# A change to a kernel

A Trainium2 kernel in raw Bass. Each change is traced through the code before it is run; then its result is given, and at the end why.

## The inputs

From the reference program:

~~~python
kernel_name = 'mk_adaln_d2_jaxref_r8_ab4df4'
~~~

The reference program's inputs, by name, type and shape:

~~~text
L0_attn_x: float32 [4, 1024, 128]
L0_attn_Wi: float32 [512, 128]
L0_attn_conv_w: float32 [256, 1, 4]
L0_attn_conv_b: float32 [256]
L0_attn_Wx: float32 [96, 256]
L0_attn_Wdt: float32 [256, 64]
L0_attn_bdt: float32 [256]
L0_attn_A_log: float32 [256, 16]
L0_attn_Dp: float32 [256]
L0_attn_Wo: float32 [128, 256]
L0_ffn_router_w: float32 [8, 128]
L0_ffn_w_gate: float32 [8, 256, 128]
L0_ffn_w_up: float32 [8, 256, 128]
L0_ffn_w_down: float32 [8, 128, 256]
L0_c: float32 [4, 128]
L0_wmod: float32 [128, 768]
L1_attn_W_in: float32 [128, 772]
L1_attn_conv_w: float32 [512, 4]
L1_attn_conv_b: float32 [512]
L1_attn_dt_bias: float32 [4]
L1_attn_A_log: float32 [4]
L1_attn_D: float32 [4]
L1_attn_rms_w: float32 [256]
L1_attn_W_out: float32 [256, 128]
L1_attn_ln_g: float32 [128]
L1_attn_ln_b: float32 [128]
L1_ffn_gate_w: float32 [8, 128]
L1_ffn_gate_b: float32 [8]
L1_ffn_expert_bias: float32 [8]
L1_ffn_w1: float32 [8, 128, 512]
L1_ffn_b1: float32 [8, 512]
L1_ffn_w2: float32 [8, 512, 128]
L1_ffn_b2: float32 [8, 128]
L1_c: float32 [4, 128]
L1_wmod: float32 [128, 768]
~~~

## The kernel

This version passes the check below. Parts that the changes do not touch are left out, as marked.

~~~python
from contextlib import ExitStack
import concourse.bass as bass
from concourse import mybir
ALU = mybir.AluOpType
ACT = mybir.ActivationFunctionType
F32 = mybir.dt.float32
BF16 = mybir.dt.bfloat16
F16 = mybir.dt.float16
AX = mybir.AxisListType.X
P = 128
NBATCH = 4
SEQ = 1024
TOKENS = NBATCH * SEQ
TILES = TOKENS // P
BT = SEQ // P
COL = 512
# ... lines 17 to 26 left out
NE = 8
# ... lines 28 to 31 left out
CHOICES = (2, 1)
WAVES = 2
WAVE_TILES = TILES // WAVES
WAVE_SLOTS = WAVE_TILES + NE - 1
SLOTS = (CHOICES[0] * TILES + NE, WAVES * WAVE_SLOTS)
# ... lines 37 to 43 left out
def mamba(nc, a, m):
    UNITS = 2 * N0
    TOTAL = NBATCH * UNITS
    BS, CS, BUS, HS, DS, XS = 4, 5, 7, 6, 5, 3
    LEAD = 3
# ... lines 49 to 73 left out
    ROWS, STORE_ROWS, LOAD_ROWS, WEIGH_OUT, FIRST_MOD, LAYER1 = 3, 11, 13, 18, 3, 8
# ... lines 75 to 121 left out
    with ExitStack() as ctx:
        sb = lambda name, shape, dt=F32: ctx.enter_context(nc.sbuf_tensor("ma_" + name, shape, dt))
        sem = lambda name: m.kept.enter_context(nc.semaphore("ma_" + name))
# ... lines 125 to 144 left out
        first_x, mod_loaded, taps_loaded, x_loaded, rest_loaded = (
            sem(n) for n in "first_x mod_loaded taps_loaded x_loaded rest_loaded".split())
        mod_done, prep, act_prep, pool_prep, xn_done, rows_moved = (
            sem(n) for n in "mod_done prep act_prep pool_prep xn_done rows_moved".split())
        (piece_done, piece_read, silu_done, z_silu_done, soft_step, ln_done, delta_done, u_done, stored, bu_done,
         decay_done, scan_done, product_done, pool_product_done, acc_done, yg_done, out_done, x_done, wo_done,
         counted, chain, var_log, rstd_done, shift_done, hat_done, logits_done, logits_read, act_carry,
         pool_carry) = (
            sem(n) for n in ("piece_done piece_read silu_done z_silu_done soft_step ln_done delta_done u_done stored "
# ... lines 154 to 156 left out
        loaded_b = [sem(f"loaded_b{i}") for i in range(BS)]
        loaded_c = [sem(f"loaded_c{i}") for i in range(CS)]
# ... lines 159 to 182 left out
        def _(sp):
# ... lines 184 to 198 left out
            def load_c(g):
# ... lines 200 to 205 left out
                sp.dma_start(row_c[g % CS][:], rows[b][2 * n + 1, col(c)].partition_broadcast(P)
                             ).then_inc(loaded_c[g % CS], 16)
# ... lines 208 to 627 left out
        def _(pool):
# ... lines 629 to 639 left out
            def times_c(g):
                n = g % N0
                pool.wait_ge(loaded_c[g % CS], 16 * (g // CS + 1))
# ... lines 643 to 647 left out
                pool.tensor_tensor(hs[:], hs[:], both(row_c[g % CS]), ALU.mult).then_inc(pool_product_done, 1)
# ... lines 649 to 669 left out
            def prepare_small():
                pool.wait_ge(rest_loaded, 16 * 10)
                pool.tensor_scalar(m.count128[:], m.count[:, 0:TILES], float(P), None, ALU.mult).then_inc(pool_prep, 1)
# ... lines 673 to 699 left out
        def _(dve):
# ... lines 701 to 718 left out
            def times_c(g, j):
# ... lines 720 to 725 left out
                dve.wait_ge(loaded_c[g % CS], 16 * (g // CS + 1))
                dve.tensor_tensor(h[g % HS][:, j, :], decay[s % DS][:], row_c[g % CS][:], ALU.mult).then_inc(product_done, 1)
# ... lines 728 to 750 left out
            def settle():
                dve.wait_ge(prep, preps[0])
# ... lines 753 to 820 left out
            for b in range(NBATCH):
                more = b + 1 < NBATCH
                for s in range(UNITS):
# ... lines 824 to 830 left out
                    for c in range(NCOL):
                        of = b - c
# ... lines 833 to 856 left out
def route(nc, a, m, layer):
    choices = CHOICES[layer]
    slots = SLOTS[layer]
# ... lines 860 to 862 left out
    MARK = 8
# ... lines 864 to 866 left out
    with ExitStack() as ctx:
        sb = lambda name, shape, dt=F32: ctx.enter_context(nc.sbuf_tensor(tag + name, shape, dt))
        sem = lambda name: m.kept.enter_context(nc.semaphore(tag + name))
        ahead_ps = ctx.enter_context(nc.psum_tensor(tag + "ahead_ps", [P, TILES * NE], F32))
        total_ps = ctx.enter_context(nc.psum_tensor(tag + "total_ps", [P, TILES * NE], F32))
        R = [P, TILES, NE]
# ... lines 873 to 884 left out
        take_ps = ctx.enter_context(nc.psum_tensor(tag + "take_ps", [P, slots], F32))
# ... lines 886 to 891 left out
        step, chosen_done, counted, marked, taken, split, spot_step = (
# ... lines 893 to 895 left out
        if layer == 0:
# ... lines 897 to 899 left out
            raw_loaded = sem("raw_loaded")
# ... lines 901 to 903 left out
            moment_step, root_step, hat_done, act_hat_done, turned, written, lg_done, back_done, back_read = (
                sem(n) for n in "moment_step root_step hat_done act_hat_done turned written lg_done back_done "
# ... lines 906 to 908 left out
        def _(pe):
            if layer == 0:
                for r in range(2):
# ... lines 912 to 914 left out
                    tr.then_inc(turned, 1)
# ... lines 916 to 941 left out
        def _(act):
            if layer == 0:
# ... lines 944 to 951 left out
                for r in range(2):
                    act.wait_ge(turned, r + 1)
# ... lines 954 to 969 left out
        def _(dve):
            steps = m.route_steps
            def step_of(ins):
                steps[0] += 1
                ins.then_inc(step, 1)
            def settle():
                dve.wait_ge(step, steps[0])
# ... lines 977 to 1021 left out
            ahead = ahead_ps[:].rearrange("p (t e) -> p t e", t=TILES)
# ... lines 1023 to 1038 left out
            where = m.where[:, 0:choices, :]
# ... lines 1040 to 1047 left out
            for k in range(choices):
                for g in range(TILES // MARK):
                    T = slice(g * MARK, (g + 1) * MARK)
                    of = k * (TILES // MARK) + g
                    before = marks + own_marks(of)
                    A, B = [P, MARK, P], [P, MARK, slots]
                    dve.tensor_tensor(in_slot[:, k, T, :], m.counth[:, 0:slots].unsqueeze(1).broadcast_to(B),
                                      slot[:, k, T].unsqueeze(2).broadcast_to(B), ALU.is_equal).then_inc(marked, 1)
                    if of not in by_act:
                        dve.tensor_tensor(at_spot[:, k, T, :], m.counth[:].unsqueeze(1).broadcast_to(A),
                                          spot[:, k, T].unsqueeze(2).broadcast_to(A), ALU.is_equal).then_inc(marked, 1)
# ... lines 1059 to 1094 left out
def sorted_experts(nc, m, layer):
    slots = SLOTS[layer]
    FB = (F0 if layer == 0 else F1) // P
    UP = 2 * F0 if layer == 0 else F1
    width = WIDTH[layer]
    GROUP, READ = 4, 8
    ROWS, AHEAD, WS, HS = 8, 4, 7, 3
    tag = f"s{layer}_"
    with ExitStack() as ctx:
        sb = lambda name, shape, dt=F32: ctx.enter_context(nc.sbuf_tensor(tag + name, shape, dt))
        sem = lambda name: m.sems["so_" + name]
        base = layer * SLOTS[0]
        ps = lambda name: [ctx.enter_context(nc.psum_tensor(f"{tag}{name}{i}", [P, COL], F32)) for i in range(2)]
# ... lines 1108 to 1114 left out
        copied, turned, turn_read, up_done, act_done, ht_done, out_done, out_read = (
            sem(n) for n in "copied turned turn_read up_done act_done ht_done out_done out_read".split())
        fetched = [sem(f"fetched{i}") for i in range(ROWS)]
        stored = [sem(f"stored{i}") for i in range(2)]
        block = ctx.enter_context(nc.Block())
        @block.gpsimd
        def _(pool):
            pool.wait_ge(m.rows_stored, 16 * NBATCH * (layer + 1))
            for s in range(slots):
                if s >= AHEAD:
                    pool.wait_ge(turned, base + s - AHEAD + 1)
                pool.indirect_dma_start(rows[s % ROWS][:], None, m.xs[layer], bass.IndirectOffsetOnAxis(
                    ap=m.take[:, s:s + 1], axis=0)).then_inc(fetched[s % ROWS], 16)
        @block.tensor
        def _(pe):
            def turn(s):
                pe.wait_ge(fetched[s % ROWS], 16 * ((base + s) // ROWS + 1))
                if s >= 2:
                    pe.wait_ge(turn_read, base + s - 1)
                pe.transpose(xt_ps[s % 2][:, 0:P], rows[s % ROWS][:], m.ident[:]).then_inc(turned, 1)
            def widen(s):
                pe.wait_ge(copied, base + s + 1)
                pe.wait_ge(turn_read, base + s + 1)
                if s >= 2:
                    pe.wait_ge(ht_done, base + s - 1)
# ... lines 1140 to 1143 left out
            def narrow(s):
                pe.wait_ge(ht_done, base + s + 1)
                if s >= 2:
                    pe.wait_ge(out_read, base + s - 1)
# ... lines 1148 to 1151 left out
            for i in range(slots + 3):
                if i < slots:
                    turn(i)
                if 1 <= i < slots + 1:
# ... lines 1156 to 1159 left out
        def _(act):
            def read_turned(s):
                act.wait_ge(turned, base + s + 1)
                if s >= 2:
                    act.wait_ge(up_done, base + s - 1)
                act.activation(xt[s % 2][:], xt_ps[s % 2][:, 0:P], ACT.Copy).then_inc(turn_read, 1)
            def activate(s):
                act.wait_ge(up_done, base + s + 1)
                if layer == 0:
                    if s >= 2:
                        act.wait_ge(ht_done, base + s - 1)
                    act.activation(act_g[s % 2][:], up_ps[s % 2][:, 0:F0], ACT.Silu).then_inc(act_done, 1)
                else:
                    if s >= HS:
                        act.wait_ge(out_done, base + s - HS + 1)
# ... lines 1175 to 1178 left out
            for i in range(slots + 1):
                if i < slots:
# ... lines 1181 to 1184 left out
        def _(dve):
            registers = [dve.alloc_register(f"{tag}owner{i}") for i in range(READ)]
            def copy_weights(s):
                if s % READ == 0:
                    dve.load(registers, m.owner[0:1, s:s + READ])
                if s >= WS:
                    dve.wait_ge(out_read, base + s - WS + 1)
                expert = dve.snap(registers[s % READ], min_val=0, max_val=NE - 1)
                dve.tensor_copy(w[s % WS][:], m.w[layer][:, bass.ds(expert, 1), :].rearrange("p o f -> p (o f)")
                                ).then_inc(copied, 1)
            def multiply(s):
                dve.wait_ge(act_done, base + s + 1)
                if s >= HS:
                    dve.wait_ge(out_done, base + s - HS + 1)
                dve.tensor_tensor(ht[s % HS][:], up_ps[s % 2][:, F0:2 * F0], act_g[s % 2][:], ALU.mult
                                  ).then_inc(ht_done, 1)
            def read_out(s):
                g, t = s // GROUP, s % GROUP
                if t == 0 and g >= 2:
                    dve.wait_ge(stored[g % 2], 16 * (base // (2 * GROUP) + g // 2))
                dve.wait_ge(out_done, base + s + 1)
                dst = outs[g % 2][:, t, :]
                if layer == 0:
                    dve.tensor_copy(dst, out_ps[s % 2][:, 0:P]).then_inc(out_read, 1)
                else:
                    dve.wait_ge(copied, base + s + 1)
                    dve.tensor_tensor(dst, out_ps[s % 2][:, 0:P], w[s % WS][:, 2 * F1 + FB:2 * F1 + FB + P], ALU.add
                                      ).then_inc(out_read, 1)
            copy_weights(0)
            copy_weights(1)
            for i in range(slots + 4):
                if layer == 0 and 1 <= i < slots + 1:
# ... lines 1217 to 1219 left out
                if i + 2 < slots:
                    copy_weights(i + 2)
        @block.sync
        def _(sp):
            for g in range(slots // GROUP):
                sp.wait_ge(out_read, base + (g + 1) * GROUP)
                sp.dma_start(m.ys[layer][g * GROUP * P:(g + 1) * GROUP * P, :].rearrange("(q p) d -> p q d", p=P),
                             outs[g % 2][:]).then_inc(stored[g % 2], 16)
            for r in range(2):
                sp.wait_ge(stored[r], 16 * ((base + slots) // (2 * GROUP)))
def middle(nc, a, m):
# ... lines 1231 to 1233 left out
    GROUP, GROUPS, FETCH = 4, 2, 4
    CONV = (2, 3)
    GATHERS = (2, 2, 2, 2, 2, 2, 2, 2)
    FIRST_GATHERS = (0, 0, 2, 2, 3, 3, 3, 3)
    SILU = 6
    CS, AHEAD = 3, 4
# ... lines 1240 to 1246 stand in the diff
        out = []
        if s == 0 and valid(b - 2):
            out += [("n11", b - 2, 0), ("n11", b - 2, 1)]
        if s == 5 and valid(b + 2):
# ... lines 1251 to 1286 left out
    updates = lambda T: T // BT * UPDATES + min(T % BT, UPDATES)
    upfreed = lambda T: T // BT * UPDATES + max(T % BT - 1, 0)
    states = lambda T: T // BT * UPDATES + max(T % BT, 1) - 1
    with ExitStack() as ctx:
        sb = lambda name, shape, dt=F32: ctx.enter_context(nc.sbuf_tensor("mi_" + name, shape, dt))
        two = lambda name, shape: [sb(f"{name}{i}", shape) for i in range(2)]
        sem = lambda name: m.kept.enter_context(nc.semaphore("mi_" + name))
# ... lines 1294 to 1298 left out
        ahead_ps, total_ps = list_ps[:, 0:WAVE_TILES * NE], list_ps[:, P:P + WAVE_TILES * NE]
        take_ps, last_lg_ps = list_ps[:, 2 * P:2 * P + WAVE_SLOTS], list_ps[:, 3 * P:3 * P + BT * NE]
# ... lines 1301 to 1318 left out
        WS, HS, ROWS, AHEAD_ROWS, READ, FB = 7, 3, 8, 4, 8, F1 // P
# ... lines 1320 to 1327 left out
        at_spot = overlay("at_spot", [P, WAVE_TILES, P], F16, at)
        in_slot = overlay("in_slot", [P, WAVE_TILES, WAVE_SLOTS], F16, at + 2 * WAVE_TILES * P)
        at += 2 * WAVE_TILES * P + 1024
        val, upto, spot_place = (overlay(n, [P, WAVE_TILES, NE], F32, at + i * 4 * WAVE_TILES * NE)
                                 for i, n in enumerate(("val", "upto", "spot_place")))
        assert at + 3 * 4 * WAVE_TILES * NE <= nc.sbuf_base
        at = (nc.sbuf_base + 31) // 32 * 32
        raw1 = sb("raw1", [P, PAD + SEQ])
        sum_rows = [overlay(f"sum_rows{i}", [P, GROUP, P], F32, at + i * 4 * COL) for i in range(2)]
        at = (nc.sbuf_base + 31) // 32 * 32
        outs = two("outs", [P, BT, P])
        expert_outs = [overlay(f"expert_outs{i}", [P, GROUP, P], F32, at + i * 4 * COL) for i in range(2)]
        xbc, sz, raw = [xbc0, xbc1], [sz0, sz1], [raw0, raw1]
        sum_rows += two("sum_rows_", [P, GROUP, P])
        rows_in = [sb(f"rows_in{i}", [P, P]) for i in range(ROWS)]
        xt = two("xt", [P, P])
        chosen = sb("chosen", [P, WAVE_TILES, NE], BF16)
        picked, past = sb("picked", [P, WAVE_TILES, NE]), sb("past", [P, NE, WAVE_TILES])
        first, spots, spot_below = (sb(n, [P, WAVE_TILES]) for n in ("first", "spots", "spot_below"))
# ... lines 1347 to 1352 stand in the diff
        yv, yq = two("yv", [P, HALVES, P]), two("yq", [P, HALVES, P])
        DT = [P, BT, HEADS]
        dt, dA, cum, elast, dtl = (two(n, DT) for n in ("dt", "dA", "cum", "elast", "dtl"))
        dtv, dte, lt = (sb(n, DT) for n in ("dtv", "dte", "lt"))
        cs = [sb(f"cs{i}", H4) for i in range(CS)]
        row_sb = sb("row_sb", [BT * HEADS, P])
        rows = [nc.dram_tensor(f"cs_rows{b}", (BT * HEADS, P), F32).ap() for b in range(NBATCH)]
# ... lines 1360 to 1364 left out
        R = [P, TILES, NE]
        keep, below, ex = (c[:].rearrange("p h l -> p (h l)")[:, 0:TILES * NE].rearrange("p (t e) -> p t e", t=TILES) for c in cs)
        total = sb("total", [P, TILES])
        names = ("piece_done piece_read silu_done conv_step combined small hats_done n10_var n10_rstd n10_xn "
                 "ln_var ln_rstd ln_shift ln_applied n11_var n11_rstd n11_xn added "
                 "dt_done dtv_done dt_step soft_done dA_done sums_done cum_done exps_done dtl_done "
                 "g_done gm_done row_read row_stored cdec_done rel_done dec_done tr_done xdt_done xdd_done bt_done cts_done m_done "
                 "st_done s_done y_done yd_done yg_done yq_done sq_done o_done rms_var rms_rstd rms_done lg_done lg_read "
                 "x_done below_done ex_done").split()
        (piece_done, piece_read, silu_done, conv_step, combined, small, hats_done, n10_var, n10_rstd, n10_xn,
         ln_var, ln_rstd, ln_shift, ln_applied, n11_var, n11_rstd, n11_xn, added,
         dt_done, dtv_done, dt_step, soft_done, dA_done, sums_done, cum_done, exps_done, dtl_done,
         g_done, gm_done, row_read, row_stored, cdec_done, rel_done, dec_done, tr_done, xdt_done, xdd_done, bt_done, cts_done, m_done,
         st_done, s_done, y_done, yd_done, yg_done, yq_done, sq_done, o_done, rms_var, rms_rstd, rms_done, lg_done, lg_read,
         x_done, below_done, ex_done) = (sem(n) for n in names)
        cs_loaded = [sem(f"cs_loaded{i}") for i in range(CS)]
        fetched = [sem(f"fetched{i}") for i in range(FETCH)]
        copied, turned, turn_read, up_done, ht_done, out_done, out_read, listed = (
            m.sems["so_" + n] for n in "copied turned turn_read up_done ht_done out_done out_read act_done".split())
        chosen_done, counted, taken, marked = (m.sems["ro_" + n] for n in "chosen_done counted taken split".split())
        before, lists = SLOTS[0], 1
# ... lines 1386 to 1392 stand in the diff
        stores = [(v * WAVE_SLOTS + k, min(v * WAVE_SLOTS + k + GROUP, (v + 1) * WAVE_SLOTS))
                  for v in range(WAVES) for k in range(0, WAVE_SLOTS, GROUP)]
# ... lines 1395 to 1400 stand in the diff
        tiles = lambda b: slice(b * BT, (b + 1) * BT)
        four = lambda t: t.unsqueeze(1).broadcast_to(H4)
        spread = lambda v: v.unsqueeze(2).broadcast_to([P, HEADS, HD])
# ... lines 1404 to 1409 left out
        def _(sp):
            def store_rows(n):
                sp.wait_ge(row_read, n + 1)
                sp.dma_start(rows[n], row_sb[:]).then_inc(row_stored, 16)
            def load_rows(T):
                b, t = divmod(T, BT)
                if t == 0:
                    sp.wait_ge(row_stored, 16 * (b + 1))
                before = T - CS
# ... lines 1419 to 1422 left out
                sp.dma_start(cs[T % CS][:].rearrange("p h l -> p (h l)"),
                             rows[b][t * HEADS:(t + 1) * HEADS, :].rearrange("h l -> (h l)").partition_broadcast(P)
                             ).then_inc(cs_loaded[T % CS], 16)
            def store_normed(n):
                sp.wait_ge(piece_read, read("back11", n, 1))
                v, first_of = divmod(n * SEQ, TOKENS // WAVES)
                sp.dma_start(m.xs_wave[v][first_of:first_of + SEQ, :].rearrange("(t p) d -> p t d", p=P),
                             m.rows[:, tiles(n), :]).then_inc(normed_stored(n), 16)
            def load_experts(i):
                two_of = slice(2 * i, 2 * i + 2)
                sp.wait_ge(yd_done, 2 * (NBATCH - 1) * BT)
# ... lines 1434 to 1445 stand in the diff
                             m.X[:, G * GROUP:(G + 1) * GROUP, :]).then_inc(out_stored, 16)
            store_rows(0)
            for T in range(CS):
                load_rows(T)
            for b in range(NBATCH):
                for s in range(BT):
# ... lines 1452 to 1458 left out
                    if s == 4 and valid(b - 2):
                        store_normed(b - 2)
                    if b == NBATCH - 1 and 2 <= s < 6:
# ... lines 1462 to 1477 stand in the diff
            def gather(n, i):
                G, k, t = n * GROUPS + i // (2 * GROUP), i // GROUP % 2, i % GROUP
                if i % (2 * GROUP) == 0:
                    wait(pool, combined, G - FETCH + 1)
                T = G * GROUP + t
                pool.indirect_dma_start(fetched_rows[G % FETCH][k][:, t, :], None, m.ys[0], bass.IndirectOffsetOnAxis(
                    ap=m.where[:, k, T:T + 1], axis=0)).then_inc(fetched[G % FETCH], 16)
# ... lines 1485 to 1510 left out
            for b in range(NBATCH):
                sent = 0
                for s in range(BT):
# ... lines 1514 to 1518 left out
                    if valid(b + 3):
                        share = FIRST_GATHERS[s] if b == 0 else GATHERS[s]
                        for i in range(sent, sent + share):
                            gather(b + 3, i)
# ... lines 1523 to 1560 stand in the diff
                i = place[key]
                bank = bank_of(key)
                wait(pe, piece_read, i if key in last_keys else i - 1)
                kind, n = key[:2]
# ... lines 1565 to 1598 left out
            def logits(n):
                pe.wait_ge(piece_read, read("n11", n, 1))
                for t in range(BT):
                    bank = lg_ps if n < NBATCH - 1 else last_lg_ps
                    mm = pe.matmul(bank[:, t * NE:(t + 1) * NE], m.hT[:, n, PAD + t * P:PAD + (t + 1) * P], m.gate1[:],
                                   start=True, stop=True)
# ... lines 1605 to 1611 stand in the diff
            def take_rows(v):
                pe.wait_ge(marked, lists + v + 1)
                for t in range(WAVE_TILES):
                    mm = pe.matmul(take_ps, at_spot[:, t, :], in_slot[:, t, :], start=(t == 0), stop=(t == WAVE_TILES - 1))
                mm.then_inc(taken, 1)
            def turn_rows(s):
                pe.wait_ge(row_fetched[s % ROWS], 16 * (rows_before + s // ROWS + 1))
# ... lines 1619 to 1625 left out
                pe.transpose(xt_ps[s % 2][:, 0:P], rows_in[s % ROWS][:], m.ident[:]).then_inc(turned, 1)
# ... lines 1627 to 1635 left out
            def narrow_rows(s):
                pe.wait_ge(ht_done, before + s + 1)
                if s >= 2:
                    pe.wait_ge(out_read, before + s - 1)
# ... lines 1640 to 1648 left out
            def turn(T):
                b, t = divmod(T, BT)
# ... lines 1651 to 1764 left out
        def _(act):
# ... lines 1766 to 1800 left out
            def exps(n):
                act.wait_ge(sums_done, n + 1)
                wait(act, row_stored, 16 * n)
# ... lines 1804 to 1819 left out
            def whole_decay(T):
                act.wait_ge(cs_loaded[T % CS], 16 * (T // CS + 1))
                wait(act, y_done, T - AHEAD + 1)
                act.activation(cdec[T % AHEAD][:], cs[T % CS][:], ACT.Exp).then_inc(cdec_done, 1)
            def spans(T):
                b, t = divmod(T, BT)
                act.wait_ge(cs_loaded[T % CS], 16 * (T // CS + 1))
# ... lines 1827 to 1917 left out
            def read_turned(s):
                act.wait_ge(turned, before + s + 1)
# ... lines 1920 to 1943 left out
        def _(dve):
            steps = [0]
            def step(ins):
                steps[0] += 1
                ins.then_inc(small, 1)
            def settle():
                dve.wait_ge(small, steps[0])
            def combine(n, g):
                G = n * GROUPS + g
                dve.wait_ge(fetched[G % FETCH], 16 * 2 * GROUP * (G // FETCH + 1))
# ... lines 1954 to 2045 left out
            def new_state(T):
# ... lines 2047 to 2053 left out
                else:
                    dve.wait_ge(s_done, updates(T))
                    for h in range(HEADS):
                        ins = dve.scalar_tensor_tensor(new[:, h, :], old[:, h, :], elast[b % 2][:, t, h:h + 1],
# ... lines 2058 to 2071 left out
            def mean_square(G):
                at = G % 2 * GROUP
                dve.wait_ge(sq_done, (G + 1) * GROUP)
                dve.tensor_scalar(rq[G % 2][:], sq_ps[:, at:at + GROUP], 1.0 / D_IN, EPS, ALU.mult, ALU.add).then_inc(rms_var, 1)
            def scale_out(G):
                b, g = divmod(G, GROUPS)
                dve.wait_ge(rms_rstd, G + 1)
                dve.wait_ge(o_done, (G + 1) * GROUP)
                dve.wait_ge(piece_read, read("back10", b, 1))
                for t in range(GROUP):
                    T = G * GROUP + t
                    dve.scalar_tensor_tensor(outs[b % 2][:, g * GROUP + t, :], o_ps[:, t * P:(t + 1) * P], rq[G % 2][:, t:t + 1],
# ... lines 2084 to 2087 left out
            def add_mixed(n):
# ... lines 2089 to 2091 left out
                step(dve.tensor_tensor(o[:], o[:], m.lng_gate[:, n, :].unsqueeze(1).broadcast_to([P, BT, P]), ALU.mult))
                settle()
# ... lines 2094 to 2098 left out
            def then(ins):
                step(ins)
                settle()
            WAVE = [P, WAVE_TILES, NE]
            numbers = m.count[:, 0:NE].unsqueeze(1).broadcast_to(WAVE)
            wave_tiles = lambda v: slice(v * WAVE_TILES, (v + 1) * WAVE_TILES)
            def choose(v):
# ... lines 2106 to 2109 left out
                dve.wait_ge(lg_read, (v + 1) * NBATCH // WAVES)
# ... lines 2111 to 2113 left out
                then(dve.scalar_tensor_tensor(val[:], val[:], float(NE), numbers, ALU.mult, ALU.add))
                then(dve.tensor_reduce(first[:], val[:], AX, ALU.min))
                then(dve.tensor_tensor(onehot, numbers, each(first[:]), ALU.is_equal))
                dve.wait_ge(counted, lists + v)
                dve.tensor_copy(chosen[:], onehot).then_inc(chosen_done, 1)
            def rank(v):
                T = wave_tiles(v)
                total, ahead = (ps.rearrange("p (t e) -> p t e", e=NE) for ps in (total_ps, ahead_ps))
                dve.wait_ge(counted, lists + v + 1)
                for e in range(NE):
                    step(dve.tensor_tensor_scan(upto[:, :, e], m.ones[:, 0:WAVE_TILES], total[:, :, e], 0.0, ALU.mult, ALU.add))
                settle()
                each = [P, NE, WAVE_TILES]
                step(dve.tensor_tensor(past[:], upto[:, WAVE_TILES - 1, :].unsqueeze(2).broadcast_to(each),
                                       m.count128[:, 0:WAVE_TILES].unsqueeze(1).broadcast_to(each), ALU.is_gt))
                step(dve.tensor_tensor(spot_place[:], upto[:], total, ALU.subtract))
                settle()
                step(dve.tensor_reduce(used[:], past[:], AX, ALU.add))
                step(dve.tensor_tensor(spot_place[:], spot_place[:], ahead, ALU.add))
                settle()
                then(dve.tensor_tensor_scan(upto_e[:], m.ones[:, 0:NE], used[:], 0.0, ALU.mult, ALU.add))
                then(dve.tensor_tensor(start[:], upto_e[:], used[:], ALU.subtract))
                then(dve.scalar_tensor_tensor(spot_place[:], start[:].unsqueeze(1).broadcast_to(WAVE), float(P), spot_place[:],
# ... lines 2137 to 2139 left out
            def split(v):
                where = m.where[:, 0, wave_tiles(v)]
                then(dve.tensor_copy(where, spots[:]))
                step(dve.tensor_scalar(parts[:, 0], where, 7, None, ALU.logical_shift_right))
                step(dve.tensor_scalar(parts[:, 1], where, P - 1, None, ALU.bitwise_and))
                settle()
                step(dve.tensor_copy(slot[:], parts[:, 0]))
                step(dve.tensor_copy(spot[:], parts[:, 1]))
                settle()
            def mark(v):
                A, B = [P, WAVE_TILES, P], [P, WAVE_TILES, WAVE_SLOTS]
                dve.wait_ge(taken, lists + v)
                step(dve.tensor_tensor(in_slot[:], m.counth[:, 0:WAVE_SLOTS].unsqueeze(1).broadcast_to(B),
                                       slot[:].unsqueeze(2).broadcast_to(B), ALU.is_equal))
                step(dve.tensor_tensor(at_spot[:], m.counth[:].unsqueeze(1).broadcast_to(A),
                                       spot[:].unsqueeze(2).broadcast_to(A), ALU.is_equal))
                settle()
                dve.tensor_tensor(in_slot[:], in_slot[:], m.ids[:, wave_tiles(v)].unsqueeze(2).broadcast_to(B), ALU.mult
                                  ).then_inc(marked, 1)
            def find_owners(v):
                S = [1, WAVE_SLOTS, NE]
                then(dve.tensor_tensor(past_tile[:], m.count[0:1, 0:WAVE_SLOTS].unsqueeze(2).broadcast_to(S),
                                       upto_e[0:1, :].unsqueeze(1).broadcast_to(S), ALU.is_ge))
                then(dve.tensor_reduce(owner[:], past_tile[:], AX, ALU.add))
                then(dve.tensor_scalar(owner[:], owner[:], float(NE - 1), None, ALU.min))
# ... lines 2165 to 2172 stand in the diff
                if k % READ == 0:
                    size = min(READ, WAVE_SLOTS - k)
                    dve.load(registers[:size], m.owner[0:1, s:s + size])
                if s >= WS:
                    dve.wait_ge(out_read, before + s - WS + 1)
                expert = dve.snap(registers[k % READ], min_val=0, max_val=NE - 1)
                dve.tensor_copy(w[s % WS][:], m.w[1][:, bass.ds(expert, 1), :].rearrange("p o f -> p (o f)")
                                ).then_inc(copied, 1)
# ... lines 2181 to 2187 stand in the diff
                                  w[s % WS][:, 2 * F1 + FB:2 * F1 + FB + P], ALU.add).then_inc(out_read, 1)
# ... lines 2189 to 2195 stand in the diff
                dve.wait_ge(sum_done, 2 * G + 1)
                dve.tensor_tensor(own, own, ys[:], ALU.add).then_inc(sum_done, 1)
            def choice_weight(k):
                over = lambda t: t.unsqueeze(2).broadcast_to(R)
                lg = m.logits[0][:].rearrange("p (t e) -> p t e", t=TILES)
                mx, onehot = m.mx[0][:, k], m.onehot[0][:, 0]
                step(dve.scalar_tensor_tensor(keep, lg, -1.0, lg, ALU.mult, ALU.max))
                step(dve.tensor_tensor(below, over(mx), lg, ALU.subtract))
                settle()
                step(dve.tensor_tensor(keep, keep, over(mx), ALU.max))
                settle()
                step(dve.scalar_tensor_tensor(keep, keep, 2 * JITTER, below, ALU.mult, ALU.is_ge))
                settle()
                dve.tensor_scalar(below, below, -1.0, 0.0, ALU.mult, ALU.min).then_inc(below_done, 1)
                if k == 1:
                    step(dve.scalar_tensor_tensor(keep, onehot, 0.0, keep, ALU.is_equal, ALU.mult))
                    settle()
                dve.wait_ge(ex_done, k + 1)
                step(dve.tensor_tensor(ex, ex, keep, ALU.mult))
                settle()
                step(dve.tensor_reduce(total[:], ex, AX, ALU.add))
                settle()
                step(dve.reciprocal(m.weight[:, k, :], total[:]))
# ... lines 2219 to 2224 stand in the diff
                part = range(c * GROUP, (c + 1) * GROUP)
                combine(0, c)
                dve.wait_ge(combined, c + 1)
                moments(m.X, "n10", n10_var, part)
# ... lines 2229 to 2312 left out
            for i in range(slots + 4):
                if i >= 4:
                    read_out(i - 4)
                if i + 2 < slots:
# ... lines 2317 to 2335 left out
                if i in SUM_AT:
                    add_expert(SUM_AT.index(i))
            for G in range(len(SUM_AT), SUMS):
                add_expert(G)
def build(nc, a, out):
    with ExitStack() as ctx:
        sb = lambda name, shape, dt=F32: ctx.enter_context(nc.sbuf_tensor(name, shape, dt))
# ... lines 2343 to 2353 left out
        m.ids = sb("ids", [P, TILES], F16)
# ... lines 2355 to 2357 left out
            m.onehot.append(sb(f"onehot{layer}", [P, CHOICES[layer], TILES, NE]))
            m.mx.append(sb(f"mx{layer}", [P, CHOICES[layer], TILES]))
        choices_kept(0)
# ... lines 2361 to 2366 stand in the diff
        m.scale = sb("scale", [P, 2, 2, NBATCH])
        m.gate = sb("gate", [P, 2, 2, NBATCH, P])
        m.wc1 = sb("wc1", [P, TAPS, D_IN])
# ... lines 2370 to 2379 left out
        m.lnb_gate = sb("lnb_gate", [P, NBATCH, P])
        m.gate1 = sb("gate1", [P, NE])
        m.gb1 = sb("gb1", [P, 2, NE])
# ... lines 2383 to 2389 stand in the diff
        m.late = ctx.enter_context(nc.semaphore("late"))
        m.rows_stored = ctx.enter_context(nc.semaphore("rows_stored"))
        m.later_loaded = ctx.enter_context(nc.semaphore("later_loaded"))
# ... lines 2393 to 2405 left out
        for name in SORTED_SEMS.split():
            m.sems["so_" + name] = ctx.enter_context(nc.semaphore("so_" + name))
        for name in ROUTE_SEMS.split():
            m.sems["ro_" + name] = ctx.enter_context(nc.semaphore("ro_" + name))
# ... lines 2410 to 2421 left out
def kernel(**inputs):
# ... lines 2423 to 2431 left out
    def experts0():
        gate, up, down = (np.asarray(inputs["L0_ffn_w_" + n]).transpose(0, 2, 1) for n in ("gate", "up", "down"))
        down = down.reshape(NE, F0 // P, P, P).transpose(2, 0, 1, 3).reshape(P, NE, F0)
        return np.ascontiguousarray(np.concatenate([gate.transpose(1, 0, 2), up.transpose(1, 0, 2), down], axis=2))
    def experts1():
        b1 = np.asarray(inputs["L1_ffn_b1"]).reshape(NE, F1 // P, P).transpose(2, 0, 1)
        return np.ascontiguousarray(np.concatenate([by_row("L1_ffn_w1"), by_row("L1_ffn_w2"), b1], axis=2))
    def pairs(v):
        b_and_c = v[RANK:].reshape(2, N0, D_IN).transpose(1, 0, 2).reshape(2 * N0, D_IN)
        return np.concatenate([v[:RANK], b_and_c], axis=0).T
    arrays = {
        "cT": np.ascontiguousarray(np.stack([np.asarray(inputs[f"L{l}_c"]).T for l in range(2)], axis=1)), "L0_wmod": laid("L0_wmod"), "L1_wmod": laid("L1_wmod"),
# ... lines 2444 to 2465 left out
    arrays["ids"] = np.arange(-TOKENS // 2, TOKENS // 2).astype(mybir.dt.np(F16)).reshape(TILES, P).T.copy()
    nc = bacc.Bacc("TRN2", target_bir_lowering=False, num_devices=1)
    aps = {}
    for name, v in arrays.items():
        aps[name] = nc.dram_tensor("in_" + name, v.shape, mybir.dt.from_np(v.dtype), kind="ExternalInput").ap()
    out = nc.dram_tensor("out", (NBATCH, SEQ, P), F32, kind="ExternalOutput").ap()
# ... lines 2472 to 2474 left out
~~~

## The check

Each version is built for the chip and then run in the instruction-level simulator with its race detector on. The run must end, and the outputs must be finite and agree with the reference within bounds. A version can fail by a data race, a semaphore race, a deadlock, NaN or inf, wrong values, a read of memory that it has not written, or a refusal by the build. The simulator fills memory that was never written with NaN and refuses most reads of bytes that still belong to an earlier tile.

## Change 1, to the kernel above

~~~diff
--- before.py
+++ after.py
@@ -1240,7 +1240,8 @@
     FIRST_LIST = (3, 3), (3, 5), (3, 5), (3, 6), (4, 0), (4, 1)
     LAST_NORM = 1, 2, 4, 6, 8
     SECOND_LIST = 9, 10, 11, 12, 13, 14
-    SUM_AT = 36, 42, 48
+    SUM_AT = 34, 37, 40, 43
+    LEAD, SECOND_FROM = 10, 18
     valid = lambda b: 0 <= b < NBATCH
     def pieces(b, s):
         n = b + 1
@@ -1347,6 +1348,7 @@
         used, upto_e, start = (sb(n, [P, NE]) for n in ("used", "upto_e", "start"))
         past_tile, owner = sb("past_tile", [1, WAVE_SLOTS, NE]), sb("owner", [1, WAVE_SLOTS])
         parts = sb("parts", [P, 2, WAVE_TILES], mybir.dt.uint32)
+        spare = sb("spare_now", [P, WAVE_SLOTS])
         slot, spot = (sb(n, [P, WAVE_TILES], F16) for n in ("slot", "spot"))
         gm, bt = two("gm", [P, P]), two("bt", [P, P])
         xdt, xdd, S = (two(n, [P, HEADS, HD]) for n in ("xdt", "xdd", "S"))
@@ -1386,7 +1388,6 @@
         row_fetched = [m.sems[f"so_fetched{i}"] for i in range(ROWS)]
         expert_stored = [m.sems[f"so_stored{i}"] for i in range(2)]
         rows_before, stores_before, sums_before = before // ROWS, before // (2 * GROUP), 2 * GROUP * (TILES // GROUP // FETCH)
-        sum_fetched = fetched
         sum_done, out_stored, late_stored = (sem("wave_" + n) for n in "sum_done out_stored late_stored".split())
         normed_stored = lambda n: m.rows_stored if n < NBATCH // 2 else late_stored
         slots = SLOTS[1]
@@ -1395,6 +1396,10 @@
         store_of = [g for g, (lo, hi) in enumerate(stores) for s in range(lo, hi)]
         SUMS = TILES // GROUP
         wave_stores = len(stores) // WAVES
+        size_of = lambda g: stores[g][1] - stores[g][0]
+        put_by = lambda g: 16 * sum(size_of(i) for i in range(g % 2, g + 1, 2))
+        expert_put = [sem(f"expert_put{i}") for i in range(2)]
+        sum_loaded, loads_before = cs_loaded + [row_stored], [len(range(i, TILES, CS)) for i in range(CS)] + [NBATCH]
         block = ctx.enter_context(nc.Block())
         col = lambda c: slice(c * COL, (c + 1) * COL)
         tok = lambda T: slice(T % BT * P, (T % BT + 1) * P)
@@ -1434,12 +1439,17 @@
                 sp.dma_start(m.w[1][:, two_of, 0:WIDTH[1] - P], a["experts1"][:, two_of, :]).then_inc(m.late, 16)
             def load_bias():
                 sp.dma_start(m.w[1][:, :, WIDTH[1] - P:], a["L1_ffn_b2"].partition_broadcast(P)).then_inc(m.late, 16)
-            def store_experts(g):
-                lo, hi = stores[g]
-                sp.wait_ge(out_read, before + hi)
-                v, base = divmod(lo, WAVE_SLOTS)
-                sp.dma_start(m.ys_wave[v][base * P:(base + hi - lo) * P, :].rearrange("(q p) d -> p q d", p=P),
-                             expert_outs[g % 2][:, 0:hi - lo, :]).then_inc(expert_stored[g % 2], 16)
+            def wait_scattered(v):
+                for g in range((v + 1) * wave_stores - 2, (v + 1) * wave_stores):
+                    sp.wait_ge(expert_put[g % 2], put_by(g))
+            def load_sums(G):
+                v, first_of = divmod(G * GROUP * P, TOKENS // WAVES)
+                first_of += v
+                if G >= len(sum_rows):
+                    sp.wait_ge(sum_done, 2 * (G - len(sum_rows) + 1))
+                sp.dma_start(sum_rows[G % len(sum_rows)][:],
+                             m.ys_wave[v][first_of:first_of + GROUP * P, :].rearrange("(t p) d -> p t d", p=P)
+                             ).then_inc(sum_loaded[G % len(sum_rows)], 16)
             def store_sums(G):
                 sp.wait_ge(sum_done, 2 * G + 2)
                 sp.dma_start(m.out[G // 2, G % 2 * COL:(G % 2 + 1) * COL, :].rearrange("(t p) d -> p t d", p=P),
@@ -1462,16 +1472,13 @@
                         load_experts(s - 2)
             load_bias()
             store_normed(NBATCH - 2)
-            for g in range(wave_stores):
-                store_experts(g)
-                if g == 1:
-                    store_normed(NBATCH - 1)
-            for g in range(wave_stores):
-                store_experts(wave_stores + g)
-                if g >= 2:
-                    store_sums(g - 2)
-            for G in range(wave_stores - 2, SUMS):
-                store_sums(G)
+            store_normed(NBATCH - 1)
+            for v in range(WAVES):
+                wait_scattered(v)
+                for G in range(v * SUMS // WAVES, (v + 1) * SUMS // WAVES):
+                    load_sums(G)
+                for G in range(v * SUMS // WAVES, (v + 1) * SUMS // WAVES):
+                    store_sums(G)
             sp.wait_ge(out_stored, 16 * SUMS)
         @block.gpsimd
         def _(pool):
@@ -1523,38 +1530,34 @@
                         sent += share
                     if s == 3 and valid(b):
                         add_bias(b)
-            def fetch_row(s, ahead):
-                if s >= ahead:
-                    pool.wait_ge(turned, before + s - ahead + 1)
+            def fetch_row(s):
+                if s >= ROWS:
+                    pool.wait_ge(turned, before + s - ROWS + 1)
                 pool.indirect_dma_start(rows_in[s % ROWS][:], None, m.xs_wave[s // WAVE_SLOTS], bass.IndirectOffsetOnAxis(
                     ap=m.take[:, s:s + 1], axis=0)).then_inc(row_fetched[s % ROWS], 16)
-            def fetch_sum(t):
-                G = t // GROUP
-                if t % GROUP == 0 and G >= len(sum_rows):
-                    pool.wait_ge(sum_done, 2 * (G - len(sum_rows) + 1))
-                pool.indirect_dma_start(sum_rows[G % len(sum_rows)][:, t % GROUP, :], None, m.ys_wave[t // WAVE_TILES],
-                                        bass.IndirectOffsetOnAxis(ap=m.where[:, 0, t:t + 1], axis=0)
-                                        ).then_inc(sum_fetched[G % len(sum_rows)], 16)
-            def wait_stored(v):
-                for r in range(2):
-                    pool.wait_ge(expert_stored[r], 16 * (stores_before + len(range(r, (v + 1) * wave_stores, 2))))
-            pool.wait_ge(listed, before + 1)
+            def put_rows(s):
+                g = store_of[s]
+                pool.wait_ge(out_read, before + s + 1)
+                pool.indirect_dma_start(m.ys_wave[s // WAVE_SLOTS], bass.IndirectOffsetOnAxis(ap=m.put[:, s:s + 1], axis=0),
+                                        expert_outs[g % 2][:, s - stores[g][0], :], None).then_inc(expert_put[g % 2], 16)
+            pool.wait_ge(listed, before + 2)
             pool.wait_ge(m.rows_stored, 16 * (NBATCH + NBATCH // 2))
+            for s in range(LEAD):
+                fetch_row(s)
             for s in range(WAVE_SLOTS):
-                fetch_row(s, AHEAD_ROWS)
-            pool.wait_ge(listed, before + 2)
-            pool.wait_ge(late_stored, 16 * (NBATCH // 2))
-            rows_first = WAVE_SLOTS + ROWS + 2
-            for s in range(WAVE_SLOTS, rows_first):
-                fetch_row(s, ROWS)
-            wait_stored(0)
-            for t in range(WAVE_TILES):
-                if rows_first + t < slots:
-                    fetch_row(rows_first + t, ROWS)
-                fetch_sum(t)
-            wait_stored(1)
-            for t in range(WAVE_TILES, TILES):
-                fetch_sum(t)
+                if s + LEAD < WAVE_SLOTS:
+                    fetch_row(s + LEAD)
+                if s == SECOND_FROM:
+                    pool.wait_ge(listed, before + 4)
+                    pool.wait_ge(late_stored, 16 * (NBATCH // 2))
+                if s >= SECOND_FROM:
+                    fetch_row(WAVE_SLOTS + 2 * (s - SECOND_FROM))
+                    fetch_row(WAVE_SLOTS + 2 * (s - SECOND_FROM) + 1)
+                put_rows(s)
+            for s in range(WAVE_SLOTS, slots):
+                if s + LEAD < slots:
+                    fetch_row(s + LEAD)
+                put_rows(s)
         @block.tensor
         def _(pe):
             def piece(key):
@@ -1605,7 +1608,7 @@
                 mm.then_inc(lg_done, 1)
             def count_ranks(v):
                 pe.wait_ge(chosen_done, lists + v + 1)
-                pe.wait_ge(listed, before + v)
+                pe.wait_ge(listed, before + 2 * v)
                 flat = chosen[:].rearrange("p t e -> p (t e)")
                 pe.matmul(ahead_ps, m.beforeb[:], flat, start=True, stop=True)
                 pe.matmul(total_ps, m.onesb[:], flat, start=True, stop=True).then_inc(counted, 1)
@@ -2165,8 +2168,16 @@
                 then(dve.tensor_copy(m.owner[:, v * WAVE_SLOTS:(v + 1) * WAVE_SLOTS], owner[:]))
             def list_rows(v):
                 dve.wait_ge(taken, lists + v + 1)
-                dve.tensor_scalar(m.take[:, v * WAVE_SLOTS:(v + 1) * WAVE_SLOTS], take_ps, float(TOKENS // 2 * (1 - v)), float(TOKENS // 2 - 1),
-                                  ALU.add, ALU.min).then_inc(listed, 1)
+                of = slice(v * WAVE_SLOTS, (v + 1) * WAVE_SLOTS)
+                if v == 0:
+                    dve.tensor_scalar(m.take[:, of], take_ps, float(TOKENS // 2), float(TOKENS // 2 - 1), ALU.add, ALU.min
+                                      ).then_inc(listed, 1)
+                else:
+                    dve.tensor_scalar(m.take[:, of], take_ps, -1.0, 0.0, ALU.add, ALU.max).then_inc(listed, 1)
+                step(dve.scalar_tensor_tensor(spare[:], take_ps, 0.0, m.spare[:], ALU.is_equal, ALU.mult))
+                settle()
+                dve.scalar_tensor_tensor(m.put[:, of], take_ps, float(TOKENS // 2 * (1 - v)), spare[:], ALU.add, ALU.add
+                                         ).then_inc(listed, 1)
             registers = [dve.alloc_register(f"wave_owner{i}") for i in range(READ)]
             def copy_weights(s):
                 v, k = divmod(s, WAVE_SLOTS)
@@ -2181,7 +2192,7 @@
             def read_out(s):
                 g = store_of[s]
                 if s == stores[g][0] and g >= 2:
-                    dve.wait_ge(expert_stored[g % 2], 16 * (stores_before + g // 2))
+                    dve.wait_ge(expert_put[g % 2], put_by(g - 2))
                 dve.wait_ge(out_done, before + s + 1)
                 dve.wait_ge(copied, before + s + 1)
                 dve.tensor_tensor(expert_outs[g % 2][:, s - stores[g][0], :], out_ps[s % 2][:, 0:P],
@@ -2189,7 +2200,7 @@
             def add_expert(G):
                 r = G % len(sum_rows)
                 ys = sum_rows[r]
-                dve.wait_ge(sum_fetched[r], 16 * (sums_before + GROUP * (G // len(sum_rows) + 1)))
+                dve.wait_ge(sum_loaded[r], 16 * (loads_before[r] + G // len(sum_rows) + 1))
                 dve.tensor_tensor(ys[:], ys[:], m.gate[:, 1, 1, G // 2, :].unsqueeze(1).broadcast_to([P, GROUP, P]), ALU.mult
                                   ).then_inc(sum_done, 1)
                 own = m.X[:, G * GROUP:(G + 1) * GROUP, :]
@@ -2219,6 +2230,9 @@
                 settle()
             for q in range(2):
                 step(dve.memset(raw[q][:, 0:PAD], 0.0))
+            step(dve.tensor_scalar(m.spare[:], m.ids[:, 0:WAVE_SLOTS], float(TOKENS + 1), None, ALU.add))
+            settle()
+            step(dve.tensor_scalar(m.ids[:, WAVE_TILES:], m.ids[:, WAVE_TILES:], 1.0, None, ALU.add))
             for k in range(CHOICES[0]):
                 choice_weight(k)
             for c in range(NCOL):
@@ -2361,6 +2375,8 @@
         m.count128 = sb("count128", [P, TILES])
         m.where = sb("where", [P, 2, TILES], mybir.dt.uint32)
         m.take = sb("take", [P, max(SLOTS)], mybir.dt.uint32)
+        m.put = sb("put", [P, SLOTS[1]], mybir.dt.uint32)
+        m.spare = sb("spare", [P, WAVE_SLOTS])
         m.weight = sb("weight", [P, 2, TILES])
         m.owner = sb("owner", [1, max(SLOTS)], mybir.dt.int32)
         m.shift = sb("shift", [P, 2, 2, NBATCH])
@@ -2383,7 +2399,7 @@
         m.xs = [nc.dram_tensor("xs0", (TOKENS, P), F32).ap()]
         m.ys = [nc.dram_tensor("ys0", (SLOTS[0] * P, P), F32).ap()]
         m.xs_wave = [nc.dram_tensor(f"xs1_{v}", (TOKENS // WAVES, P), F32).ap() for v in range(WAVES)]
-        m.ys_wave = [nc.dram_tensor(f"ys1_{v}", (WAVE_SLOTS * P, P), F32).ap() for v in range(WAVES)]
+        m.ys_wave = [nc.dram_tensor(f"ys1_{v}", (TOKENS + 1 + WAVE_SLOTS * P, P), F32).ap() for v in range(WAVES)]
         m.mod_rows = nc.dram_tensor("mod_rows", (NBATCH, 14, P), F32).ap()
         m.out = out
         m.kept = ctx
~~~

### Trace

1. The hunks, in order.
   - `SUM_AT` goes from three entries to `34, 37, 40, 43`. `LEAD, SECOND_FROM = 10, 18` is added.
   - A new SBUF tile `spare_now` [128, 23] is allocated.
   - `sum_fetched` is removed. `size_of`, `put_by`, two `expert_put` semaphores, `sum_loaded` (three `cs_loaded` plus `row_stored`) and `loads_before` are added.
   - SP loses `store_experts` and gains `wait_scattered` and `load_sums`. Its tail is rewritten.
   - Pool: `fetch_row` uses `ROWS`. `fetch_sum` and `wait_stored` go, and `put_rows` scatters into `ys_wave`.
   - PE: `count_ranks` waits `before + 2 * v`.
   - DVE: `list_rows` writes `take` and `put`, with two `listed` increments. `read_out` and `add_expert` wait on other semaphores than before.
   - DVE start: `m.spare` is built and the second half of `m.ids` gains 1.
   - `m.put` and `m.spare` are allocated. `ys_wave` grows to 4096 + 1 + 2944 = 7041 rows.

2. Constants: `WAVE_TILES` = 16, `WAVE_SLOTS` = 23, `SLOTS` = (72, 46), so `before` = 72. `stores` has groups of 4, 4, 4, 4, 4, 3 per wave: 12 groups, `wave_stores` = 6.

3. Are the ids still exact? `m.ids[p, t]` is -2048 + 128t + p in fp16. After the +1, columns 16 to 31 hold 1 to 2048, and fp16 is exact there. Wave 0 holds -2048 to -1, so 0 in `take_ps` now means an empty place in both waves. `m.spare` reads columns 0 to 22 before the change to 16 to 31, with `settle()` between. It holds 2049 + 128k + p, at most 4992. The printed reader of `m.ids` in this block is `mark`, on the same engine and many settles later.

4. Can an index be wrong or out of bounds?
   - Wave 0: a real place gives id + 2048 = 0..2047. An empty one gives 2048 + 2049 + 128k + p = 4097..7040, and the last row is 7040.
   - Wave 1: a real place gives 1..2048. An empty one gives 2049..4992.
   - No index repeats within a wave, which the Trainium skill's DMA page requires within one scatter.
   - `take` becomes min(2048, 2047) for empty places in wave 0 and max(-1, 0) in wave 1, both legal rows of 2048.
   - `load_sums` reads from G * 512 mod 2048 plus v: rows 0..2047 or 1..2048. Every token has one slot, so each of those rows is written.

5. Operands: `scalar_tensor_tensor` on `take_ps` has one PSUM tensor input and one SBUF tensor, which the skill's PSUM page allows for VectorE. `spare` is written by a `step`, and `settle()` stands before the `put` instruction. Wave 1 rewrites `spare` on the same engine, many settles later.

6. `listed`: two increments per wave, both from DVE. `count_ranks(1)` waits 74, so both reads of `take_ps` for wave 0 finish before its own matmuls write that bank. Pool waits 74, then 76. Is `put` covered by 74? It is the second increment of wave 0, and nothing of wave 1 can increment before `count_ranks(1)` passes, so yes. `logits(3)` writes the same bank, behind `n11` of batch 3; the placement of `list_rows(0)` is in left-out lines, though `FIRST_LIST` ends at (4, 1), ahead of `LAST_NORM`.

7. Pool, wave 0. Fetches 0 to 9 come first. `fetch_row(8)` waits `turned` 73 and `fetch_row(9)` waits 74. At s = 0, `fetch_row(10)` waits 75 (turn 2), then `put_rows(0)` waits `out_read` 73. Could PE need a put before turn 2? `narrow_rows` needs only `out_read`, and `read_out(8)` is the first to wait on a put: `put_by(0)` = 64, puts 0..3. Put 3 sits behind `fetch_row(13)`, which needs turn 5. That is earlier than slot 8, so no cycle.

8. Pool, middle. For s = 13..17 there are only puts. At s = 18 it waits `listed` 76 and `late_stored` 32. `SECOND_LIST` ends at 14, where DVE has done `read_out(10)`, needing `put_by(0)` only. `store_normed(3)` now precedes all expert waits on SP, so nothing there blocks it. Then rows 23 and 24 wait turns 15 and 16; at s = 22 rows 31 and 32 wait turns 23 and 24. Turn 24 follows narrowing near slot 21 and `out_read` near slot 19 or 20, whose group 5 needs `put_by(3)`, puts 12..15, already issued. The order holds.

9. Pool, wave 1: s = 23 fetches row 33 (turn 25), up to row 45 at s = 35. `read_out(31)` is group 8 and needs put 26, behind `fetch_row(36)`, which needs turn 28. No cycle. Each `rows_in` slot is reused only after its turn, so `row_fetched` has one transfer in flight per semaphore.

10. `expert_put`: up to four DMAs share one semaphore. The skill warns that intermediate values say nothing about individual transfers. The waits are on full totals: `put_by(4)` = 16 * 12 = 192, `put_by(5)` = 16 * 11 = 176. Can group 6 supply part of 192? Its puts need `out_read` of slot 23, and `read_out(23)` first waits for 192. So the total is complete before group 6 starts. Group 7 behaves the same against 176.

11. `sum_loaded`: four `sum_rows` buffers and four semaphores. `cs_loaded` ended at 11, 11 and 10 loads of 16; `row_stored` had four. `loads_before` = [11, 11, 10, 4]. The old increments were awaited by ACT and by SP's `load_rows`, long before `wait_scattered(0)`. `load_sums(4)` waits `sum_done` 2, reached after its buffer was read in `add_expert(0)`.

12. SP tail against DVE: at i = 34 `add_expert(0)` needs load 0, which needs puts through 22. `read_out(30)`, issued at i = 34, already needs `put_by(5)`, hence put 22. SP issues loads 0..3 before waiting for sums, stores 0..3, then waits for wave 1's puts. Pool never waits on SP's sums. Final additions G = 4..7 follow all `read_out` calls, so the last puts can finish.

13. Overlays: `sum_rows` 0 and 1 lie with `raw1`, whose conv users finish before experts produce sums. `expert_outs` reuse is gated by `put_by(g - 2)`.

14. Growth is about 370 bytes per partition and two semaphores; neither total can be formed from the printed lines. Several scatters write one DRAM tensor while in flight. Their rows are disjoint by step 4; the Trainium skill does not say how a checker covers an indirect destination.

15. Forecast: no fault follows from the printed code. The riskiest access is the scatter into `ys_wave` followed by `load_sums`, closed by `sp.wait_ge(expert_put[g % 2], put_by(g))` and the disjoint spare rows. Remaining doubt rests on treatment of overlapping scatters and on the totals. A pass is expected.

Verdict before the run: it passes the check (chance of passing: 77 in 100).

### Result

The version passed the check.

## Why change 1 passed

A near version failed with a data race:

~~~text
RaceCondition: Single-core race (core 0)
WRITE(ys1_0) without proper synchronization with prior op WRITE(ys1_0) that updates mi_expert_put0 to 48, but this WRITE only waited on mi_expert_put0 >= 0. Both are SDMA packets (numbered per (queue, engine) ring, over the whole run, in the order their producers registered them): prior is packets on SWDGE queue 0 (qPoolDynamic) engines 4,5,6,7,8,9,10,11,12,13,14,15 (#151 on engine 0); current is packets on SWDGE queue 0 (qPoolDynamic) engines 11,12,13,14,15 (#155 on engine 0): the two DMAs spray these bytes over their engines differently (or the simulator does not know which engine moves whic [cut]
[cut]
~~~

From that version to this one (the hunks that bear on the fault; 2 others are left out):

~~~diff
--- before.py
+++ after.py
@@ -2174,5 +2175,8 @@
                 else:
                     dve.tensor_scalar(m.take[:, of], take_ps, -1.0, 0.0, ALU.add, ALU.max).then_inc(listed, 1)
-                dve.tensor_scalar(m.put[:, of], take_ps, float(TOKENS // 2 * (1 - v)), None, ALU.add).then_inc(listed, 1)
+                step(dve.scalar_tensor_tensor(spare[:], take_ps, 0.0, m.spare[:], ALU.is_equal, ALU.mult))
+                settle()
+                dve.scalar_tensor_tensor(m.put[:, of], take_ps, float(TOKENS // 2 * (1 - v)), spare[:], ALU.add, ALU.add
+                                         ).then_inc(listed, 1)
             registers = [dve.alloc_register(f"wave_owner{i}") for i in range(READ)]
             def copy_weights(s):
@@ -2227,4 +2231,6 @@
             for q in range(2):
                 step(dve.memset(raw[q][:, 0:PAD], 0.0))
+            step(dve.tensor_scalar(m.spare[:], m.ids[:, 0:WAVE_SLOTS], float(TOKENS + 1), None, ALU.add))
+            settle()
             step(dve.tensor_scalar(m.ids[:, WAVE_TILES:], m.ids[:, WAVE_TILES:], 1.0, None, ALU.add))
             for k in range(CHOICES[0]):
@@ -2393,5 +2400,5 @@
         m.ys = [nc.dram_tensor("ys0", (SLOTS[0] * P, P), F32).ap()]
         m.xs_wave = [nc.dram_tensor(f"xs1_{v}", (TOKENS // WAVES, P), F32).ap() for v in range(WAVES)]
-        m.ys_wave = [nc.dram_tensor(f"ys1_{v}", (TOKENS // WAVES + 1, P), F32).ap() for v in range(WAVES)]
+        m.ys_wave = [nc.dram_tensor(f"ys1_{v}", (TOKENS + 1 + WAVE_SLOTS * P, P), F32).ap() for v in range(WAVES)]
         m.mod_rows = nc.dram_tensor("mod_rows", (NBATCH, 14, P), F32).ap()
         m.out = out
~~~

The place that could most easily break is the scatter of empty slots in `put_rows`. Pool issues these DMAs into one DRAM tensor, and consecutive scatters on Pool have no wait on each other's `expert_put`. So no two scatters that can be in flight together may name the same row. The Trainium skill supplies the rule: two DMAs through one engine or queue are not ordered; only a completion semaphore orders them.

Here `m.spare` holds `m.ids[:, 0:WAVE_SLOTS]` plus 4097, that is 2049 + 128k + p. `list_rows` adds it only where `take_ps` is 0. Empty places therefore go to rows 4097 to 7040 in wave 0 and 2049 to 4992 in wave 1. Tokens use 0 to 2047 and 1 to 2048, and `ys_wave` has 7041 rows.

The near version wrote `m.put` as `take_ps` plus 2048 or 0 alone. Every empty place then went to row 2048 in wave 0 and row 0 in wave 1. The message reports exactly such a pair: two Pool writes to `ys1_0`, the later having waited only on `mi_expert_put0 >= 0`. The message names no row; row 2048 is the likely one. `load_sums` reads neither spare row, so the near fault appears to upset only the checker (not run on a chip).

The trace in hindsight. The forecast was right. Step 4 decided it, with step 14: rows of different scatters are disjoint.

False words:
- Step 6, "both reads of take_ps": wave 0 has three reads (`take`, the `is_equal` product, `put`). The wait for 74 still covers them.
- Step 7, "narrow_rows needs only out_read": it also waits `ht_done`. Neither printed wait names a put, so the conclusion holds.
- Step 8, "puts 12..15": `put_by(3)` is 128, so puts 4..7 and 12..15.
- Step 12, "read_out(30), issued at i = 34, already needs put_by(5)": the wait belongs to `read_out(27)`, at i = 31, the first slot of group 7. The order still holds.

Step 6 on `logits(3)`, the slot estimates in step 8 and the overlays in step 13 rest on left-out lines. The pass settles, in the simulator, the doubts over space and over unordered scatters to disjoint rows.

To carry over. When row gathers become scatters issued back to back into one DRAM tensor, check the destinations of padding entries too: across DMAs with no wait between them, no row may repeat, even one that is never read.
